# Grouped nine-tap convolution, conditioned shift, sign-matrix product, scaled residual add

A Trainium2 kernel in raw Bass, and a series of changes to it. Each change is traced through the code, then its result is given.

The kernel works through sixteen image pairs as eight doubles, with `x` passing through the twelve slots of `x_nat`. The scalar, vector and Pool engines rearrange the pairs into `x_phase`, and DMAs on the sync, scalar and Pool queues carry them on into `x_blk`; the tensor engine convolves it with `toeplitz` weights into the three `ps_conv` banks, and the vector engine adds a conditioned shift on the way out. The result is split into high and low parts (`hi`, `lo`) and multiplied by sign matrices held in `signs`: eight plain products for the first double, seven combined products per later double. The vector engine adds the scaled sums into `x_nat`, and the sync engine stores them. Explicit semaphores, many of them counted per double, order every crossing between engines and DMA queues.

## The inputs

The reference program's inputs, by name, type and shape:

~~~text
x: float32 [32, 64, 1024]
cond_128: float32 [32, 128]
fside_S_0: float32 [64]
L0_cond_weight: float32 [64, 16, 9]
L0_cond_c_weight: float32 [64, 128]
L0_ffn_kernel: bool [1024, 1024]
L0_ffn_scale: float32 []
~~~

## The kernel

This version passes the check below.

~~~python
import concourse.bass as bass
from concourse import mybir
from contextlib import ExitStack
F32 = mybir.dt.float32
F32R = mybir.dt.float32r
ALU = mybir.AluOpType
ACT = mybir.ActivationFunctionType
P = 128
N, C, L = 32, 64, 1024
TAPS, PAD, GROUPS = 9, 4, 4
CG = C // GROUPS
B = P // CG
M = L // B
K = M // 2
PITCH = 136
BLK_PITCH = 136
PAIRS = N * C // P
DOUBLES = PAIRS // 2
SLOTS = 12
NG = 2 * GROUPS
KH = B // 2
D = 128
BANK = 512
FH = L // BANK
PIECE = BANK // 2
WARM = 14, 2
T = 2 * B
FIRST_BLOCKS = {("ACT", 0): (2, 3), ("SP", 0): (0, 1), ("POOL", 1): (4, 5), ("SP", 1): (6,), ("ACT", 1): (7,)}
FIRST_ORDER = (2, 0, 3, 1), (4, 6, 5, 7)
EARLY = 8
Q_SPLIT = 5
PLAIN = (("A12", "B21", "A"), ("A12", "B22", "B"), ("A22", "B21", "C"), ("A22", "B22", "E"), ("A11", "B11", "A"),
         ("A11", "B12", "B"), ("A21", "B11", "C"), ("A21", "B12", "E"))
CONV_AFTER = {4: 0, 6: 1}
PLAIN_SUMS = {"A": (0, 0), "B": (0, 1), "C": (1, 0), "E": (1, 1)}
PLAIN_BANK = {"P2": "B", "P1": "A", "P5": "C"}
PLAIN_DONE = {"A": 5, "B": 6, "C": 7, "E": 8}
OPERANDS = "A11", "A12", "S1", "S2", "S3", "S4", "A22"
SPLITS = {"A": ("A11", "A12"), "S12": ("S1", "S2"), "S34": ("S3", "S4"), "A22": ("A22",)}
SPLIT_OF = {k: of for of, ks in SPLITS.items() for k in ks}
PRODUCTS = "P1", "P2", "P3", "P4", "P5", "P6", "P7"
OPERAND_OF = {"P1": "A11", "P2": "A12", "P3": "S4", "P4": "A22", "P5": "S1", "P6": "S2", "P7": "S3"}
PRODUCT_OF = {operand: name for name, operand in OPERAND_OF.items()}
SIGNS_OF = {"P1": "B11", "P2": "B21", "P3": "B22", "P4": "T4", "P5": "T1", "P6": "T2", "P7": "T3"}
SUMS = {"C11_P2": (0, 0, "B"), "C11_P1": (0, 0, "A"), "C12_A": (0, 1, "A"), "C22_C": (1, 1, "C"),
        "C22_A": (1, 1, "A"), "C12_C": (0, 1, "C"), "C21_A": (1, 0, "A")}
PRODUCT_READ = {"C11_P2": "P2", "C11_P1": "P1", "C12_A": "P6", "C22_C": "P5", "C22_A": "P7", "C12_C": "P3",
                "C21_A": "P4"}
def conv_product_kernel(nc, x, cond, bias, weight, c_weight, w_bool, scale, shift_dram, out):
    x_pairs = x.rearrange("(j a) c l -> j (a c) l", a=2)
    out_pairs = out.rearrange("(j a) c l -> j (a c) l", a=2)
    ctx = ExitStack()
    with ctx:
        def sb(name, shape, dt=F32):
            return ctx.enter_context(nc.sbuf_tensor(name, shape, dt))
        def ps(name, shape):
            return ctx.enter_context(nc.psum_tensor(name, shape, F32))
        def sem(name):
            return ctx.enter_context(nc.semaphore(name))
        x_phase = [sb(f"x_phase{s}", [P, B, PITCH]) for s in range(2)]
        x_blk = [sb(f"x_blk{s}", [P, NG, BLK_PITCH]) for s in range(2)]
        y_two = [sb(f"y_two{r}", [P, 2, B, C]) for r in range(2)]
        y_sum = [sb(f"y_sum{r}", [P, 2, B, C]) for r in range(2)]
        sums = sb("sums", [P, 4, KH, 2, C])
        s_sum = {k: sums[:, n] for n, k in enumerate(("S1", "S2", "S3", "S4"))}
        hi_all = sb("hi", [P, len(OPERANDS), KH, P], F32R)
        lo_all = sb("lo", [P, len(OPERANDS), KH, P], F32R)
        hi = {k: hi_all[:, n] for n, k in enumerate(OPERANDS)}
        lo = {k: lo_all[:, n] for n, k in enumerate(OPERANDS)}
        hi["A21"], lo["A21"] = hi["S4"], lo["S4"]
        x_nat = sb("x_nat", [P, SLOTS, PAD + L + PAD])
        ident = sb("ident", [C, C])
        w_bytes = sb("w_bytes", [P, B, L], mybir.dt.uint8)
        signs = {k: sb(f"sign_{k}", [P, KH, BANK], F32R) for k in ("B11", "B21", "B22", "T1", "T2", "T3", "T4")}
        signs["B12"] = signs["T4"]
        set_0 = sb("set_0", [P, 3 * K * NG])
        set_1 = w_bytes[:, :, :].rearrange("p u f -> p (u f)").bitcast(F32)[:, 0:3 * K * NG]
        dif = [of[:, 0:2 * K * NG].rearrange("p (e b k) -> p e b k", e=2, b=NG) for of in (set_0[:, :], set_1)]
        odd = [of[:, 2 * K * NG:3 * K * NG].rearrange("p (b k) -> p b k", b=NG) for of in (set_0[:, :], set_1)]
        taps_nat = sb("taps_nat", [C, CG, TAPS])
        taps_exp = sums[0:C].rearrange("o k u a c -> o (k u a c)").rearrange("o (t c q) -> o t c q", t=T, c=CG)
        toeplitz = sb("toeplitz", [P, 3, GROUPS, B, CG])
        warm = sb("warm", [P, BANK], mybir.dt.bfloat16)
        cond_nat = sb("cond_nat", [N, D])
        cw_nat = sb("cw_nat", [C, D])
        cond_t = sb("cond_t", [D, N])
        cw_t = sb("cw_t", [D, C])
        bias_rows = sb("bias_rows", [N, C])
        ones = sb("ones", [N, P])
        early_rows = sb("early_rows", [N, EARLY, C])
        act_warm = sb("act_warm", [C, 1])
        shift_rows = sb("shift_rows", [N, C])
        shift_0 = sb("shift_0", [P, EARLY, C])
        shift = sb("shift", [P, PAIRS, C])
        scale_col = sb("scale_col", [P, 1])
        scale2_col = sb("scale2_col", [P, 1])
        ps_conv = ps("ps_conv", [P, 3, GROUPS, B, CG])
        bank = {k: ps(f"ps_{k}", [P, BANK])[:, :] for k in ("A", "B", "C")}
        ps_toep = ps("ps_toep", [P, 2, B, C])
        ps_last = ps_toep.rearrange("r s u o -> r s (u o)")
        bank["E"] = ps_last[:, 0]
        ps_small = ps_conv[:, 2].rearrange("d g u o -> d (g u o)")
        ps_cond = ps_small[:, 0:N]
        ps_cw = ps_small[:, N:N + C]
        ps_ctx = bank["B"][0:N, 0:C]
        ps_early = bank["C"][:, 0:EARLY * C]
        taps_in, small_in, bias_in, scale_in, shift_in, warm_ok = map(
            sem, ("taps_in", "small_in", "bias_in", "scale_in", "shift_in", "warm_ok"))
        table_ok, ones_ok, rows_ok = sem("table_ok"), sem("ones_ok"), sem("rows_ok")
        w_in = [sem(f"w_in{half}") for half in range(2)]
        x_first = [sem(f"x_first{j}") for j in range(4)]
        x_in = [sem(f"x_in{s}") for s in range(2)]
        blk_first = [[sem(f"blk_first{r}_{a}") for a in range(NG)] for r in range(2)]
        blk_in = [[sem(f"blk_in{s}_{h}") for h in range(2)] for s in range(2)]
        blk_early = sem("blk_early")
        y_in = [sem(f"y_in{s}") for s in range(2)]
        ident_zero, ident_ok, taps_zero, pads_ok, scale_ok, early_done, early_ok = map(
            sem, ("ident_zero", "ident_ok", "taps_zero", "pads_ok", "scale_ok", "early_done", "early_ok"))
        exp_ok, toep_done, toep_ok, small_done, small_ok, ctx_done, shift_ok, shift_out = map(
            sem, ("exp_ok", "toep_done", "toep_ok", "small_done", "small_ok", "ctx_done", "shift_ok", "shift_out"))
        both_ok = sem("both_ok")
        sign_ok = {k: sem(f"sign_ok_{k}") for k in signs}
        conv_done = [sem(f"conv_done{r}") for r in range(2)]
        y_ok = sem("y_ok")
        hi_0 = {k: sem(f"hi_0_{k}") for k in ("A11", "A12", "A21", "A22")}
        lo_0 = {k: sem(f"lo_0_{k}") for k in hi_0}
        plain_done, plain_summed = sem("plain_done"), {k: sem(f"plain_summed_{k}") for k in PLAIN_SUMS}
        phase_ok = [sem(f"phase_ok{r}") for r in range(2)]
        dif_ok = [sem(f"dif_ok{r}") for r in range(2)]
        odd_ok = [sem(f"odd_ok{r}") for r in range(2)]
        m_done = [sem(f"m{n + 1}_done") for n in range(3)]
        mid_ok, y_even_ok, y_odd_ok = map(sem, ("mid_ok", "y_even_ok", "y_odd_ok"))
        s_ok = {k: sem(f"ok_{k}") for k in s_sum}
        hi_ok = {k: sem(f"hi_ok_{k}") for k in SPLITS}
        lo_ok = {k: sem(f"lo_ok_{k}") for k in SPLITS}
        done = {k: sem(f"done_{k}") for k in PRODUCTS}
        summed = {k: sem(f"summed_{k}") for k in SUMS}
        tail_done, tail_ok = sem("tail_done"), sem("tail_ok")
        stored = [sem(f"stored{j}") for j in range(PAIRS)]
        block = ctx.enter_context(nc.Block())
        def runs(d, ahead):
            return d + ahead // 2 < DOUBLES
        def last(d):
            return d == DOUBLES - 1
        def order(d, r):
            return 2 * (d - 2) + r
        def line(d, r, lo_, hi_):
            return x_nat[:, (2 * d + r) % SLOTS, lo_:hi_]
        def row(ap, d, r):
            return ap[2 * d + r]
        def columns(f):
            return PAD + f * BANK, PAD + (f + 1) * BANK
        def wait_blocks(eng, d, r, h):
            if d == 0:
                for a in FIRST_ORDER[h]:
                    eng.wait_ge(blk_first[r][a], 16)
            elif (d, r, h) == (1, 0, 1):
                eng.wait_ge(blk_early, 16 * GROUPS)
            else:
                eng.wait_ge(blk_in[r][h], 16 * GROUPS * (d - 1 if (r, h) == (0, 1) else d))
        def to_block(eng, r, a, landed):
            i, g = a // GROUPS, a % GROUPS
            eng.dma_start(x_blk[r][:, 2 * g + i, 0:M + 1], x_phase[r][a * CG:(a + 1) * CG, :, 0:M + 1]
                          ).then_inc(landed, 16)
        def first_blocks(eng, of, r):
            eng.wait_ge(phase_ok[r], B)
            for h in range(2):
                for a in FIRST_BLOCKS.get((of, h), ()):
                    to_block(eng, r, a, blk_first[r][a])
        def first_phases(copy, q):
            return copy(x_phase[0][:, q, 0:M + 1], x_nat[:, 0, :].rearrange("r (m q) -> r q m", q=B)[:, q])
        def expand_taps(copy, lo_, hi_):
            flat_taps = sums[0:C].rearrange("o k u a c -> o (k u a c)")
            start = flat_taps[:, B - 1 + lo_ * (P - 1):]
            skewed = bass.AP(start.tensor, start.offset, [start.ap[0], [P - 1, hi_ - lo_], [P, TAPS], [B, CG]])
            return copy(skewed, taps_nat[:, :, :].rearrange("o c k -> o k c").unsqueeze(1)
                        .to_broadcast([C, hi_ - lo_, TAPS, CG]))
        def toeplitz_of(copy, s):
            return copy(toeplitz[:, s].rearrange("r g u o -> r u g o"),
                        ps_toep[:, s].rearrange("r u (g o) -> r u g o", g=GROUPS))
        def signs_in(eng, half):
            rows = slice(half * KH, (half + 1) * KH)
            eng.dma_start(w_bytes[:, rows, :], w_bool.rearrange("(m p) f -> m p f", p=B)[:, rows, :]).then_inc(w_in[half], 16)
        def operand(k):
            if k in s_sum:
                return s_sum[k]
            half = slice(0, KH) if k in ("A11", "A21") else slice(KH, B)
            return y_sum[int(k[1]) - 1][:, :, half, :].rearrange("m i u c -> m u i c")
        def group(k):
            if k == "A":
                return y_sum[0][:, :, :, :].rearrange("m i u c -> m u i c")
            if k in ("S12", "S34"):
                n = 0 if k == "S12" else 2
                return sums[:, n:n + 2].rearrange("m n u i c -> m (n u i c)")
            return operand(k)
        def parts(of, k):
            n = OPERANDS.index(SPLITS[k][0])
            both = of[:, n:n + len(SPLITS[k])]
            if k in ("S12", "S34"):
                return both.rearrange("m n u c -> m (n u c)")
            return both.rearrange("m n u (i c) -> m (n u) i c", i=2)
        def images(ap):
            return ap.rearrange("m u (i c) -> m u i c", i=2)
        @block.sync
        def _(sp):
            def load(d, r, landed):
                if 2 * d + r >= SLOTS:
                    sp.wait_ge(stored[2 * d + r - SLOTS], 16)
                sp.dma_start(line(d, r, PAD, PAD + L), row(x_pairs, d, r)).then_inc(landed, 16)
            def to_blocks(d, r):
                if d < 3:
                    sp.wait_ge(conv_done[r], 2 * d)
                else:
                    sp.wait_ge(dif_ok[r], 2 * (d - 2))
                    sp.wait_ge(odd_ok[r], d - 2)
                sp.wait_ge(phase_ok[r], B * (d + 1))
                for a in range(NG):
                    to_block(sp, r, a, blk_in[r][a // GROUPS])
            def store(d, r):
                if d == 0:
                    for k, (of, f) in PLAIN_SUMS.items():
                        if of == r:
                            sp.wait_ge(plain_summed[k], 1)
                else:
                    for k, (of, f, b) in SUMS.items():
                        if of == r and not (last(d) and k == "C21_A"):
                            sp.wait_ge(summed[k], d)
                sp.dma_start(row(out_pairs, d, r), line(d, r, PAD, PAD + L)).then_inc(stored[2 * d + r], 16)
            def store_last(d):
                for k in ("C22_C", "C22_A"):
                    sp.wait_ge(summed[k], d)
                sp.dma_start(out_pairs[2 * d + 1][:, BANK:L], line(d, 1, *columns(1))).then_inc(stored[2 * d + 1], 16)
                for piece in range(2):
                    sp.wait_ge(tail_ok, piece + 2)
                    c = piece * PIECE
                    sp.dma_start(out_pairs[2 * d + 1][:, c:c + PIECE], line(d, 1, PAD + c, PAD + c + PIECE)
                                 ).then_inc(stored[2 * d + 1], 16)
            def step(d):
                if runs(d, 4):
                    to_blocks(d + 2, 0)
                    load(d + 3, 0, x_in[0]) if runs(d, 6) else None
                    to_blocks(d + 2, 1)
                    load(d + 3, 1, x_in[1]) if runs(d, 6) else None
                store(d, 0)
                if last(d):
                    store_last(d)
                else:
                    store(d, 1)
            load(0, 0, x_first[0])
            load(0, 1, x_first[1])
            signs_in(sp, 0)
            first_blocks(sp, "SP", 0)
            first_blocks(sp, "SP", 1)
            load(1, 0, x_first[2])
            signs_in(sp, 1)
            load(1, 1, x_first[3])
            sp.wait_ge(conv_done[0], 2)
            sp.wait_ge(phase_ok[0], 2 * B)
            for a in range(GROUPS):
                to_block(sp, 0, a, blk_in[0][0])
            load(2, 0, x_in[0])
            to_blocks(1, 1)
            load(2, 1, x_in[1])
            for d in range(DOUBLES):
                step(d)
            for j in range(PAIRS - 1):
                sp.wait_ge(stored[j], 16)
            sp.wait_ge(stored[PAIRS - 1], 16 * 3)
        @block.gpsimd
        def _(pool):
            pool.dma_start(bias_rows[:, :], bias.to_broadcast([N, C])).then_inc(bias_in, 16)
            nc.gpsimd.memset(ident[:, :], 0.0).then_inc(ident_zero, 1)
            pool.wait_ge(ident_zero, 1)
            nc.gpsimd.affine_select(out=ident[:, :], in_=ident[:, :], compare_op=ALU.not_equal, fill=1.0,
                                    base=0, pattern=[[-1, C]], channel_multiplier=1).then_inc(ident_ok, 1)
            nc.gpsimd.memset(ones[:, :], 1.0).then_inc(ones_ok, 1)
            nc.gpsimd.memset(x_nat[:, :, 0:PAD], 0.0).then_inc(pads_ok, 1)
            nc.gpsimd.memset(x_nat[:, :, PAD + L:PAD + L + PAD], 0.0).then_inc(pads_ok, 1)
            pool.dma_start(scale_col[:, :], scale.to_broadcast([P, 1])).then_inc(scale_in, 16)
            first_blocks(pool, "POOL", 0)
            first_blocks(pool, "POOL", 1)
            shift_by_image = shift_dram.rearrange("a (i j o) -> (a i) j o", i=2, j=PAIRS)
            pool.wait_ge(shift_ok, 1)
            pool.dma_start(shift_by_image.rearrange("i j o -> j i o"), shift_rows[:, :]).then_inc(shift_out, 16)
            pool.wait_ge(x_first[2], 16)
            for h in range(2):
                wait_blocks(pool, 0, 0, h)
            nc.gpsimd.tensor_copy(x_phase[0][:, :, 0:M + 1],
                                  x_nat[:, 2, :].rearrange("r (m q) -> r q m", q=B)).then_inc(phase_ok[0], B)
            pool.wait_ge(conv_done[0], 2)
            pool.wait_ge(phase_ok[0], 2 * B)
            for a in range(GROUPS, NG):
                to_block(pool, 0, a, blk_early)
            pool.wait_ge(shift_out, 16)
            for i in range(2):
                pool.dma_start(shift[i * K:(i + 1) * K].rearrange("p j o -> p (j o)"),
                               shift_by_image[i:i + 1].rearrange("i j o -> i (j o)").to_broadcast([K, PAIRS * C])
                               ).then_inc(shift_in, 16)
            def differences(d, r):
                if d > 2:
                    pool.wait_ge(m_done[0], order(d - 1, r) + 1)
                    pool.wait_ge(m_done[2], order(d - 1, r) + 1)
                elif r == 1:
                    for k in ("B11", "B12", "B21", "B22", "T3"):
                        pool.wait_ge(sign_ok[k], KH)
                for h in range(2):
                    wait_blocks(pool, d, r, h)
                if r == 1:
                    pool.wait_ge(s_ok["S4"], d - 1)
                for e in range(2):
                    nc.gpsimd.tensor_tensor(dif[r][:, e], x_blk[r][:, :, e:e + M:2], x_blk[r][:, :, e + 1:e + 1 + M:2][:, :, 0:K],
                                            ALU.subtract).then_inc(dif_ok[r], 1)
            for d in range(2, DOUBLES):
                for r in range(2):
                    differences(d, r)
        @block.scalar
        def _(act):
            act.dma_start(taps_nat[:, :, :], weight).then_inc(taps_in, 16)
            act.dma_start(cond_nat[:, :], cond).then_inc(small_in, 16)
            act.dma_start(cw_nat[:, :], c_weight).then_inc(small_in, 16)
            act.wait_ge(ident_ok, 1)
            nc.scalar.copy(act_warm[:, :], ident[:, 0:1]).then_inc(table_ok, 1)
            act.wait_ge(pads_ok, 2)
            act.wait_ge(x_first[0], 16)
            first_phases(nc.scalar.copy, slice(Q_SPLIT, B)).then_inc(phase_ok[0], B - Q_SPLIT)
            first_blocks(act, "ACT", 0)
            act.wait_ge(toep_done, 1)
            toeplitz_of(nc.scalar.copy, 0).then_inc(toep_ok, 1)
            first_blocks(act, "ACT", 1)
            def sign(k):
                rows = 0 if k[1] == "2" else KH
                f = int(k[2]) - 1
                nc.scalar.activation(signs[k][:, :, :], w_bytes[:, rows:rows + KH, f * BANK:(f + 1) * BANK],
                                     ACT.Copy, bias=-0.5, scale=1.0).then_inc(sign_ok[k], KH)
            def to_phases(d, r):
                if d == 1:
                    act.wait_ge(x_first[2 + r], 16)
                else:
                    act.wait_ge(x_in[r], 16 * (d - 1))
                for h in range(2):
                    wait_blocks(act, d - 1, r, h)
                nc.scalar.copy(x_phase[r][:, :, 0:M + 1],
                               line(d, r, 0, PAD + L + PAD).rearrange("r (m q) -> r q m", q=B)).then_inc(phase_ok[r], B)
            def odd_blocks(d, r):
                if d > 2:
                    act.wait_ge(m_done[1], order(d - 1, r) + 1)
                elif r == 1:
                    for k in ("B11", "B12", "B21", "B22", "T3"):
                        act.wait_ge(sign_ok[k], KH)
                for h in range(2):
                    wait_blocks(act, d, r, h)
                nc.scalar.copy(odd[r], x_blk[r][:, :, 1:1 + M:2]).then_inc(odd_ok[r], 1)
            def to_parity(d, r):
                act.wait_ge(lo_ok["A" if r == 0 else "A22"], d - 1)
                for k in (("S2", "S3", "S4") if r == 0 else ("S1", "S3")):
                    act.wait_ge(s_ok[k], d - 1)
                for p, made in ((0, y_even_ok), (1, y_odd_ok)):
                    act.wait_ge(made, order(d, r) + 1)
                    for i in range(2):
                        act.dma_start(y_sum[r][p::2, i], y_two[r][i * K:(i + 1) * K, p]).then_inc(y_in[r], 16)
            def high_0(k):
                act.wait_ge(y_ok, 3 if k == "A12" else 4 * int(k[1]))
                nc.scalar.copy(images(hi[k]), operand(k)).then_inc(hi_0[k], 1)
            def high_part(k, d):
                if k in ("S12", "S34"):
                    for part in SPLITS[k]:
                        act.wait_ge(s_ok[part], d)
                elif d == 1:
                    act.wait_ge(y_ok, 12 if k == "A" else 16)
                else:
                    act.wait_ge(y_in[0 if k == "A" else 1], 16 * 4 * (d - 1))
                if d > 1:
                    for part in SPLITS[k]:
                        act.wait_ge(done[PRODUCT_OF[part]], d - 1)
                else:
                    act.wait_ge(plain_done, {"A": 6, "S12": 1, "S34": 8, "A22": 4}[k])
                nc.scalar.copy(parts(hi_all, k), group(k)).then_inc(hi_ok[k], 1)
            def step(d):
                high_part("A22", d)
                if runs(d, 2) and d > 1:
                    odd_blocks(d + 1, 0)
                high_part("S34", d)
                if runs(d, 2):
                    odd_blocks(d + 1, 1)
                if runs(d, 4):
                    to_phases(d + 2, 0)
                    to_phases(d + 2, 1)
                if runs(d, 2):
                    to_parity(d + 1, 0)
                    to_parity(d + 1, 1)
                    high_part("A", d + 1)
                    high_part("S12", d + 1)
            def first_double():
                act.wait_ge(w_in[0], 16)
                sign("B21")
                sign("B22")
                high_0("A12")
                high_0("A22")
                high_0("A11")
                act.wait_ge(w_in[1], 16)
                sign("B11")
                to_phases(1, 1)
                sign("B12")
                high_0("A21")
                to_phases(2, 0)
                high_part("A", 1)
                to_phases(2, 1)
                high_part("S12", 1)
                odd_blocks(2, 0)
            first_double()
            for d in range(1, DOUBLES):
                step(d)
        @block.vector
        def _(dve):
            nc.vector.memset(warm[:, :], 0.0).then_inc(warm_ok, 1)
            nc.vector.memset(taps_exp, 0.0).then_inc(taps_zero, 1)
            dve.wait_ge(pads_ok, 2)
            dve.wait_ge(x_first[0], 16)
            first_phases(nc.vector.tensor_copy, slice(0, Q_SPLIT)).then_inc(phase_ok[0], Q_SPLIT)
            dve.wait_ge(taps_zero, 1)
            dve.wait_ge(taps_in, 16)
            for half in range(2):
                expand_taps(nc.vector.tensor_copy, half * B // 2, (half + 1) * B // 2).then_inc(exp_ok, 1)
            dve.wait_ge(x_first[1], 16)
            nc.vector.tensor_copy(x_phase[1][:, :, 0:M + 1],
                                  x_nat[:, 1, :].rearrange("r (m q) -> r q m", q=B)).then_inc(phase_ok[1], B)
            dve.wait_ge(toep_done, 2)
            toeplitz_of(nc.vector.tensor_copy, 1).then_inc(toep_ok, 1)
            dve.wait_ge(small_done, 2)
            nc.vector.tensor_copy(cond_t[:, :], ps_cond).then_inc(small_ok, 1)
            nc.vector.tensor_copy(cw_t[:, :], ps_cw).then_inc(small_ok, 1)
            dve.wait_ge(ctx_done, 1)
            dve.wait_ge(bias_in, 16)
            nc.vector.tensor_tensor(shift_rows[:, :], ps_ctx, bias_rows[:, :], ALU.add).then_inc(shift_ok, 1)
            dve.wait_ge(shift_ok, 1)
            dve.wait_ge(ident_ok, 1)
            nc.vector.tensor_tensor(early_rows[:, :, :], shift_rows[:, :].unsqueeze(1).to_broadcast([N, EARLY, C]),
                                    ident[0:N, 0:EARLY].unsqueeze(2).to_broadcast([N, EARLY, C]), ALU.mult
                                    ).then_inc(rows_ok, 1)
            dve.wait_ge(early_done, 1)
            nc.vector.tensor_copy(shift_0[:, :, :].rearrange("m n o -> m (n o)"), ps_early).then_inc(early_ok, 1)
            def sign_sums(k, left, op, right, u=slice(0, KH)):
                nc.vector.tensor_tensor(signs[k][:, u, :], left, right, op).then_inc(sign_ok[k], u.stop - u.start)
            def plain(k, u=slice(0, KH)):
                return signs[k][:, u, :].bitcast(F32)
            def add_shift(d, r, i):
                dve.wait_ge(conv_done[r], 2 * d + i + 1)
                if i == 0:
                    dve.wait_ge(early_ok, 1)
                if d == 1 and i == 0:
                    for k in (("A11", "A12") if r == 0 else ("A21", "A22")):
                        dve.wait_ge(lo_0[k], 1)
                pieces = [(slice(0, B), 2)]
                if (d, r, i) == (0, 0, 1):
                    pieces = [(slice(KH, B), 1), (slice(0, KH), 1)]
                for u, halves in pieces:
                    nc.vector.tensor_tensor(
                        y_sum[r][:, i, u].rearrange("m u (g o) -> m g u o", g=GROUPS), ps_conv[:, i, :, u],
                        shift_0[:, 4 * d + 2 * r + i].rearrange("m (g o) -> m g o", g=GROUPS).unsqueeze(2)
                        .to_broadcast([P, GROUPS, u.stop - u.start, CG]), ALU.add).then_inc(y_ok, halves)
            def low_0(k):
                dve.wait_ge(hi_0[k], 1)
                nc.vector.tensor_tensor(images(lo[k]), operand(k), images(hi[k]).bitcast(F32), ALU.subtract
                                        ).then_inc(lo_0[k], 1)
            def fast_y(d, r):
                n = order(d, r)
                even, uneven = (y_two[r][:, p].rearrange("m u (g o) -> m g u o", g=GROUPS) for p in range(2))
                dve.wait_ge(m_done[1], n + 1)
                dve.wait_ge(shift_in, 32)
                if d > 2:
                    dve.wait_ge(y_in[r], 16 * 4 * (d - 2))
                nc.vector.tensor_tensor(uneven, ps_conv[:, 1],
                                        shift[:, 2 * d + r].rearrange("m (g o) -> m g o", g=GROUPS).unsqueeze(2)
                                        .to_broadcast([P, GROUPS, B, CG]), ALU.add).then_inc(mid_ok, 1)
                dve.wait_ge(mid_ok, n + 1)
                dve.wait_ge(m_done[0], n + 1)
                nc.vector.tensor_tensor(even, ps_conv[:, 0], uneven, ALU.add).then_inc(y_even_ok, 1)
                dve.wait_ge(m_done[2], n + 1)
                nc.vector.tensor_tensor(uneven, uneven, ps_conv[:, 2], ALU.subtract).then_inc(y_odd_ok, 1)
            def combine(k, d):
                left, op, right = {"S1": ("A21", ALU.add, "A22"), "S2": ("S1", ALU.subtract, "A11"),
                                   "S3": ("A11", ALU.subtract, "A21"), "S4": ("A12", ALU.subtract, "S2")}[k]
                if d == 1:
                    dve.wait_ge(toep_done, 2)
                if k in ("S1", "S3"):
                    if d == 1:
                        dve.wait_ge(y_ok, 16)
                    else:
                        for r in range(2):
                            dve.wait_ge(y_in[r], 16 * 4 * (d - 1))
                if d > 1:
                    dve.wait_ge(lo_ok[SPLIT_OF[k]], d - 1)
                for part in (left, right):
                    if part in s_ok:
                        dve.wait_ge(s_ok[part], d)
                nc.vector.tensor_tensor(operand(k), operand(left), operand(right), op).then_inc(s_ok[k], 1)
            def low_part(k, d):
                dve.wait_ge(hi_ok[k], d)
                if d > 1:
                    for part in SPLITS[k]:
                        dve.wait_ge(done[PRODUCT_OF[part]], d - 1)
                else:
                    dve.wait_ge(plain_done, {"A": 6, "S12": 1, "S34": 8, "A22": 4}[k])
                nc.vector.tensor_tensor(parts(lo_all, k), group(k), parts(hi_all, k).bitcast(F32), ALU.subtract
                                        ).then_inc(lo_ok[k], 1)
            def sum_up(k, d):
                r, f, b = SUMS[k]
                dve.wait_ge(done[PRODUCT_READ[k]], d)
                before = {"C11_P1": "C11_P2", "C22_A": "C22_C", "C12_C": "C12_A"}.get(k)
                if before:
                    dve.wait_ge(summed[before], d)
                there = line(d, r, *columns(f))
                nc.vector.scalar_tensor_tensor(there, bank[b], scale2_col[:, :], there,
                                               ALU.mult, ALU.add).then_inc(summed[k], 1)
            def finish_last(d):
                dve.wait_ge(done["P7"], d)
                there = line(d, 1, *columns(0))
                nc.vector.scalar_tensor_tensor(there, bank["A"], scale2_col[:, :], there,
                                               ALU.mult, ALU.add).then_inc(tail_ok, 1)
                dve.wait_ge(tail_ok, 1)
                for piece in range(2):
                    c = PAD + piece * PIECE
                    dve.wait_ge(tail_done, piece + 1)
                    there = line(d, 1, c, c + PIECE)
                    nc.vector.scalar_tensor_tensor(there, ps_last[:, piece, 0:PIECE], scale2_col[:, :], there,
                                                   ALU.mult, ALU.add).then_inc(tail_ok, 1)
            def plain_sum(b):
                r, f = PLAIN_SUMS[b]
                dve.wait_ge(plain_done, PLAIN_DONE[b])
                there = line(0, r, *columns(f))
                nc.vector.scalar_tensor_tensor(there, bank[b], scale2_col[:, :], there, ALU.mult, ALU.add
                                               ).then_inc(plain_summed[b], 1)
            def first_double():
                LOW, HIGH = slice(0, KH // 2), slice(KH // 2, KH)
                add_shift(0, 0, 0)
                add_shift(0, 0, 1)
                low_0("A12")
                add_shift(0, 1, 0)
                add_shift(0, 1, 1)
                dve.wait_ge(scale_in, 16)
                nc.vector.tensor_scalar(scale2_col[:, :], scale_col[:, :], 2.0, 0.0, ALU.mult, ALU.add
                                        ).then_inc(scale_ok, 1)
                low_0("A22")
                low_0("A11")
                for half in range(2):
                    dve.wait_ge(w_in[half], 16)
                sign_sums("T3", w_bytes[:, 0:KH, BANK:L], ALU.subtract, w_bytes[:, KH:B, BANK:L])
                dve.wait_ge(toep_ok, 2)
                nc.vector.tensor_tensor(toeplitz[:, 2], toeplitz[:, 0], toeplitz[:, 1], ALU.add).then_inc(both_ok, 1)
                low_0("A21")
                dve.wait_ge(sign_ok["T3"], KH)
                dve.wait_ge(sign_ok["B11"], KH)
                sign_sums("T2", plain("T3"), ALU.add, plain("B11"))
                dve.wait_ge(scale_ok, 1)
                plain_sum("A")
                dve.wait_ge(sign_ok["T2"], KH)
                dve.wait_ge(sign_ok["B22"], KH)
                sign_sums("T1", plain("B22", LOW), ALU.subtract, plain("T2", LOW), LOW)
                add_shift(1, 0, 0)
                sign_sums("T1", plain("B22", HIGH), ALU.subtract, plain("T2", HIGH), HIGH)
                add_shift(1, 0, 1)
                plain_sum("B")
                plain_sum("C")
                low_part("A", 1)
                add_shift(1, 1, 0)
                add_shift(1, 1, 1)
                for k in s_sum:
                    combine(k, 1)
                plain_sum("E")
                low_part("S12", 1)
            def last_signs(u):
                dve.wait_ge(sign_ok["B21"], KH)
                dve.wait_ge(plain_done, len(PLAIN))
                sign_sums("T4", plain("B21", u), ALU.subtract, plain("T2", u), u)
            def step(d):
                if d > 1:
                    sum_up("C21_A", d - 1)
                    combine("S3", d)
                    low_part("S12", d)
                    combine("S4", d)
                sum_up("C11_P2", d)
                sum_up("C11_P1", d)
                if runs(d, 2):
                    fast_y(d + 1, 0)
                low_part("A22", d)
                if runs(d, 2):
                    fast_y(d + 1, 1)
                if d == 1:
                    last_signs(slice(0, KH // 2))
                if last(d):
                    low_part("S34", d)
                    for k in ("C22_C", "C12_A", "C12_C", "C22_A"):
                        sum_up(k, d)
                    finish_last(d)
                else:
                    sum_up("C12_A", d)
                    low_part("S34", d)
                    if d == 1:
                        last_signs(slice(KH // 2, KH))
                    sum_up("C22_C", d)
                    sum_up("C22_A", d)
                    low_part("A", d + 1)
                    combine("S1", d + 1)
                    sum_up("C12_C", d)
                    combine("S2", d + 1)
            first_double()
            for d in range(1, DOUBLES):
                step(d)
        @block.tensor
        def _(pe):
            def keep_busy(count):
                for _ in range(count):
                    nc.tensor.matmul(bank["A"], warm[:, 0:P], warm[:, :], start=True, stop=True)
            pe.wait_ge(warm_ok, 1)
            keep_busy(WARM[0])
            pe.wait_ge(ident_ok, 1)
            pe.wait_ge(exp_ok, 2)
            for s in range(2):
                for u in range(B):
                    now = nc.tensor.transpose(ps_toep[:, s, u], taps_exp[:, B * s + u].rearrange("o c q -> o (c q)"),
                                              ident[:, :])
                now.then_inc(toep_done, 1)
            pe.wait_ge(small_in, 32)
            nc.tensor.transpose(ps_cond, cond_nat[:, :], ident[0:N, 0:N]).then_inc(small_done, 1)
            nc.tensor.transpose(ps_cw, cw_nat[:, :], ident[:, :]).then_inc(small_done, 1)
            keep_busy(WARM[1])
            def contexts():
                pe.wait_ge(small_ok, 2)
                nc.tensor.matmul(ps_ctx, cond_t[:, :], cw_t[:, :], start=True, stop=True).then_inc(ctx_done, 1)
            def early_shift():
                pe.wait_ge(ones_ok, 1)
                pe.wait_ge(rows_ok, 1)
                nc.tensor.matmul(ps_early, ones[:, :], early_rows[:, :, :].rearrange("k n o -> k (n o)"),
                                 start=True, stop=True).then_inc(early_done, 1)
            def conv(d, r):
                for h in range(2):
                    if d > 0:
                        wait_blocks(pe, d, r, h)
                    if r == 1 or d > 0:
                        pe.wait_ge(y_ok, 8 * d + 4 * r + 2 * h - 2)
                    for a in FIRST_ORDER[h]:
                        g = a - h * GROUPS
                        if d == 0:
                            pe.wait_ge(blk_first[r][a], 16)
                        for s in range(2):
                            now = nc.tensor.matmul(ps_conv[:, h, g].rearrange("m u o -> m (u o)"),
                                                   x_blk[r][:, 2 * g + h, s:s + M],
                                                   toeplitz[:, s, g].rearrange("r u o -> r (u o)"),
                                                   start=(s == 0), stop=(s == 1))
                        if (d, r, h, a) == (0, 0, 0, FIRST_ORDER[0][0]):
                            contexts()
                        if (d, r, h, a) == (0, 0, 1, FIRST_ORDER[1][0]):
                            early_shift()
                    now.then_inc(conv_done[r], 1)
            def fast_conv(d, r):
                n = order(d, r)
                if n == 0:
                    pe.wait_ge(y_ok, 16)
                    pe.wait_ge(both_ok, 1)
                for m, taps, read in ((1, 2, mid_ok), (0, 0, y_even_ok), (2, 1, y_odd_ok)):
                    if n:
                        pe.wait_ge(read, n)
                    if m == 1:
                        pe.wait_ge(odd_ok[r], d - 1)
                    else:
                        pe.wait_ge(dif_ok[r], 2 * (d - 2) + (1 if m == 0 else 2))
                    for g in range(GROUPS):
                        both = slice(2 * g, 2 * g + 2)
                        of = odd[r][:, both] if m == 1 else dif[r][:, m // 2, both]
                        now = nc.tensor.matmul(ps_conv[:, m, g].rearrange("m u o -> m (u o)"),
                                               of.rearrange("r b k -> r (b k)"),
                                               toeplitz[:, taps, g].rearrange("r u o -> r (u o)"), start=True, stop=True)
                    now.then_inc(m_done[m], 1)
            def product(k, d, dest, start, stop, free=None, before=0, c=0, signal=None):
                of = OPERAND_OF[k]
                pe.wait_ge(hi_ok[SPLIT_OF[of]], d)
                if free and (before or d > 1):
                    pe.wait_ge(summed[free], d - 1 + before)
                if d == 1 and k in PLAIN_BANK:
                    pe.wait_ge(plain_summed[PLAIN_BANK[k]], 1)
                if d == 1:
                    pe.wait_ge(sign_ok[SIGNS_OF[k]], KH)
                for part in (hi, lo):
                    if part is lo:
                        pe.wait_ge(lo_ok[SPLIT_OF[of]], d)
                    for u in range(KH):
                        now = nc.tensor.matmul(dest, part[of][:, u, :],
                                               signs[SIGNS_OF[k]][:, KH - 1 - u, c:c + dest.shape[-1]],
                                               start=start and u == 0 and part is hi,
                                               stop=stop and u == KH - 1 and part is lo, skip_group_check=True)
                now.then_inc(signal if signal else done[k], 1)
            def first_double():
                for n, (of, k, b) in enumerate(PLAIN):
                    pe.wait_ge(hi_0[of], 1)
                    pe.wait_ge(sign_ok[k], KH)
                    opens = n < 4
                    for part in (hi, lo):
                        if part is lo:
                            pe.wait_ge(lo_0[of], 1)
                        for u in range(KH):
                            now = nc.tensor.matmul(bank[b], part[of][:, u, :], signs[k][:, KH - 1 - u, :],
                                                   start=opens and u == 0 and part is hi,
                                                   stop=not opens and u == KH - 1 and part is lo, skip_group_check=True)
                    now.then_inc(plain_done, 1)
                    if n in CONV_AFTER:
                        conv(1, CONV_AFTER[n])
            def step(d):
                product("P2", d, bank["B"], True, True, "C11_P2")
                product("P1", d, bank["A"], True, False, "C21_A")
                if runs(d, 2):
                    fast_conv(d + 1, 0)
                    fast_conv(d + 1, 1)
                if last(d):
                    product("P5", d, bank["C"], True, False, "C12_C")
                    product("P6", d, bank["A"], False, False, "C11_P1", 1)
                    product("P3", d, bank["C"], False, True, "C22_C", 1)
                    product("P7", d, bank["A"], False, False, "C12_A", 1)
                else:
                    product("P6", d, bank["A"], False, False, "C11_P1", 1)
                    product("P5", d, bank["C"], True, False, "C12_C")
                    product("P7", d, bank["A"], False, False, "C12_A", 1)
                    product("P3", d, bank["C"], False, True, "C22_C", 1)
                if last(d):
                    pe.wait_ge(plain_summed["E"], 1)
                    for piece in range(2):
                        product("P4", d, ps_last[:, piece, 0:PIECE], True, True, None, 0, piece * PIECE, tail_done)
                else:
                    product("P4", d, bank["A"], False, True, "C22_A", 1)
            pe.wait_ge(toep_ok, 2)
            conv(0, 0)
            conv(0, 1)
            first_double()
            for d in range(1, DOUBLES):
                step(d)
    return nc
def kernel(x, cond_128, fside_S_0, L0_cond_weight, L0_cond_c_weight, L0_ffn_kernel, L0_ffn_scale):
    import numpy as np
    import concourse.bacc as bacc
    from concourse.bass_utils import run_bass_kernel_spmd
    nc = bacc.Bacc("TRN2", target_bir_lowering=False, num_devices=1)
    arrays = {
        "x": np.ascontiguousarray(x),
        "cond": np.ascontiguousarray(cond_128),
        "bias": np.ascontiguousarray(fside_S_0).reshape(1, C),
        "weight": np.ascontiguousarray(L0_cond_weight),
        "c_weight": np.ascontiguousarray(L0_cond_c_weight),
        "w_bool": np.ascontiguousarray(L0_ffn_kernel),
        "scale": np.ascontiguousarray(L0_ffn_scale).reshape(1, 1),
    }
    args = [nc.dram_tensor(name, a.shape, mybir.dt.from_np(a.dtype), kind="ExternalInput").ap()
            for name, a in arrays.items()]
    shift_dram = nc.dram_tensor("shift_dram", (1, N * C), F32, kind="Internal").ap()
    out = nc.dram_tensor("out", (N, C, L), F32, kind="ExternalOutput").ap()
    conv_product_kernel(nc, *args, shift_dram, out)
    r = run_bass_kernel_spmd(nc, [arrays], core_ids=[0])
    return r.results[0]["out"]
~~~

## The check

Each version is built for the chip and then run in the instruction-level simulator with its race detector on. The run must end, and the outputs must be finite and agree with the reference within bounds. A version can fail by a data race (a PSUM bank conflict among them), a semaphore race, a deadlock, NaN or inf, wrong values, a read of memory that it has not written, or a refusal by the build. The simulator fills memory that was never written with NaN and refuses most reads of bytes that still belong to an earlier tile.

## Change 1, to the kernel above

~~~diff
--- before.py
+++ after.py
@@ -405,8 +405,8 @@
                 to_phases(2, 0)
                 high_part("A", 1)
                 to_phases(2, 1)
+                odd_blocks(2, 0)
                 high_part("S12", 1)
-                odd_blocks(2, 0)
             first_double()
             for d in range(1, DOUBLES):
                 step(d)
@@ -438,7 +438,7 @@
                                     ident[0:N, 0:EARLY].unsqueeze(2).to_broadcast([N, EARLY, C]), ALU.mult
                                     ).then_inc(rows_ok, 1)
             dve.wait_ge(early_done, 1)
-            nc.vector.tensor_copy(shift_0[:, :, :].rearrange("m n o -> m (n o)"), ps_early).then_inc(early_ok, 1)
+            nc.vector.tensor_copy(shift_0[:, 0:EARLY].rearrange("m n o -> m (n o)"), ps_early).then_inc(early_ok, 1)
             def sign_sums(k, left, op, right, u=slice(0, KH)):
                 nc.vector.tensor_tensor(signs[k][:, u, :], left, right, op).then_inc(sign_ok[k], u.stop - u.start)
             def plain(k, u=slice(0, KH)):
~~~

The change moves the scalar engine's `odd_blocks(2, 0)` ahead of `high_part("S12", 1)` and writes the `early_ok` copy's destination as `shift_0[:, 0:EARLY]`. Two things are to be checked: whether the `blk_in` counts that `odd_blocks(2, 0)` awaits can be reached without `hi_ok["S12"]`, and whether `shift_0[:, 0:EARLY]` covers every row that `add_shift` reads.

With d = 2 and r = 0, `odd_blocks(2, 0)` takes neither the `m_done` nor the `sign_ok` branch. Its `wait_blocks` calls await `blk_in[0][0]` at 128 and `blk_in[0][1]` at 64. The sync engine's four `to_block(sp, 0, a, blk_in[0][0])` calls add 64, and `to_blocks(2, 0)` in its `step(0)` adds 64 to each. That call awaits `conv_done[0]` at 4 and `phase_ok[0]` at 24; the last 8 of the 24 come from `to_phases(2, 0)`, earlier on the scalar engine. `conv(1, 0)` follows the fifth plain product, so it stands behind waits on `hi_0`, `lo_0`, `sign_ok`, the blocks of pair 2 and `y_ok` up to 8. `hi_ok["S12"]` at 1 is awaited only by `low_part("S12", 1)`, last in the vector engine's `first_double`, and by products of `step(1)`. No circle forms, and `odd[0]` lies in `set_0`, which `high_part` never touches.

`EARLY` is 8 and `shift_0` is `[P, EARLY, C]`, so `shift_0[:, 0:EARLY]` names all 8 rows, filled from 512 columns of `ps_early`. `add_shift` reads row 4d + 2r + i with each index 0 or 1, so rows 0 to 7, all covered.

Verdict: it passes the check.

Result: the version passed the check.

## Change 2, to the kernel above

~~~diff
--- before.py
+++ after.py
@@ -578,14 +578,19 @@
                     combine("S3", d)
                     low_part("S12", d)
                     combine("S4", d)
-                sum_up("C11_P2", d)
-                sum_up("C11_P1", d)
+                if d > 1:
+                    sum_up("C11_P2", d)
+                    sum_up("C11_P1", d)
                 if runs(d, 2):
                     fast_y(d + 1, 0)
+                if d == 1:
+                    sum_up("C11_P2", d)
+                    sum_up("C11_P1", d)
                 low_part("A22", d)
                 if runs(d, 2):
                     fast_y(d + 1, 1)
                 if d == 1:
+                    plain_sum("E")
                     last_signs(slice(0, KH // 2))
                 if last(d):
                     low_part("S34", d)
@@ -595,9 +600,9 @@
                 else:
                     sum_up("C12_A", d)
                     low_part("S34", d)
+                    sum_up("C22_C", d)
                     if d == 1:
                         last_signs(slice(KH // 2, KH))
-                    sum_up("C22_C", d)
                     sum_up("C22_A", d)
                     low_part("A", d + 1)
                     combine("S1", d + 1)
@@ -614,9 +619,11 @@
             pe.wait_ge(warm_ok, 1)
             keep_busy(WARM[0])
             pe.wait_ge(ident_ok, 1)
-            pe.wait_ge(exp_ok, 2)
+            pe.wait_ge(exp_ok, 1)
             for s in range(2):
                 for u in range(B):
+                    if (s, u) == (0, B // 2):
+                        pe.wait_ge(exp_ok, 2)
                     now = nc.tensor.transpose(ps_toep[:, s, u], taps_exp[:, B * s + u].rearrange("o c q -> o (c q)"),
                                               ident[:, :])
                 now.then_inc(toep_done, 1)
~~~

The change reorders the vector engine's work in `step(1)`, placing a `plain_sum("E")` call there, and splits the tensor engine's `exp_ok` wait in two. Two things are to be checked: whether the first `B // 2` transposes read only `taps_exp` entries complete at `exp_ok` 1, and whether `plain_sum("E")` adds its bank into `x_nat` exactly once in the whole program.

`expand_taps` writes flat position 7 + 127t + 128k + 8c, which is entry t + k of `taps_exp`. The first half has t = 0 to 3 and touches entries 0 to 11; the second has t = 4 to 7 and touches entries 4 to 15. The first four transposes read entries 0 to 3, complete at `exp_ok` 1, and the wait at `(0, B // 2)` covers the rest. This place holds.

`plain_sum("E")` now stands both in `first_double` and in `step(1)`. The first call raises `plain_summed["E"]` to 1. The sync engine's `store(0, 1)` waits for exactly that 1 and starts a DMA reading all of `line(0, 1, PAD, PAD + L)`. The second call waits only for `plain_done` at 8, already reached, and writes `columns(1)` of the same `x_nat` slot. The vector engine never waits on `stored[1]`, so this write races the store's read.

Bank `E` is still unchanged, so the second call also adds it a second time. That could show only when outputs are compared; the race arises at the write itself.

Verdict: it fails with a data race.

Result: the version failed with a data race.

~~~text
RaceCondition: Single-core race (core 0)
WRITE(x_nat) without proper synchronization with prior op READ(x_nat) that updates stored1 to 16, but this WRITE only waited on stored1 >= 0. The prior op is SDMA packets on HWDGE queue of SP (qSPDynamicHW) engines 0,1,2,3,4,5,6,7,8,9,10,11,12,13,14,15 (#45 on engine 0).
Prior Instruction I-111 :  SP DMACopy wait:S[plain_summed_E]>=1 out=[dt.float32@out_set+131072:[[1024, 128], [1, 1024]]] in=[dt.float32@x_nat_set+1036:[[12384, 128], [1, 1024]]] queue=qSPDynamicHW mode=Copy oob_is_err=True cce_op=AluOpType.bypass single_packet=False ant_dge_precooked=True  update:S[stored1]+=16
[cut]
~~~

## Change 3, to the kernel above

~~~diff
--- before.py
+++ after.py
@@ -585,8 +585,6 @@
                 low_part("A22", d)
                 if runs(d, 2):
                     fast_y(d + 1, 1)
-                if d == 1:
-                    last_signs(slice(0, KH // 2))
                 if last(d):
                     low_part("S34", d)
                     for k in ("C22_C", "C12_A", "C12_C", "C22_A"):
@@ -595,8 +593,6 @@
                 else:
                     sum_up("C12_A", d)
                     low_part("S34", d)
-                    if d == 1:
-                        last_signs(slice(KH // 2, KH))
                     sum_up("C22_C", d)
                     sum_up("C22_A", d)
                     low_part("A", d + 1)
@@ -614,9 +610,11 @@
             pe.wait_ge(warm_ok, 1)
             keep_busy(WARM[0])
             pe.wait_ge(ident_ok, 1)
-            pe.wait_ge(exp_ok, 2)
+            pe.wait_ge(exp_ok, 1)
             for s in range(2):
                 for u in range(B):
+                    if (s, u) == (0, B // 2):
+                        pe.wait_ge(exp_ok, 2)
                     now = nc.tensor.transpose(ps_toep[:, s, u], taps_exp[:, B * s + u].rearrange("o c q -> o (c q)"),
                                               ident[:, :])
                 now.then_inc(toep_done, 1)
@@ -636,8 +634,8 @@
                 for h in range(2):
                     if d > 0:
                         wait_blocks(pe, d, r, h)
-                    if r == 1 or d > 0:
-                        pe.wait_ge(y_ok, 8 * d + 4 * r + 2 * h - 2)
+                    if (d, r, h) == (0, 1, 1):
+                        pe.wait_ge(y_ok, 2)
                     for a in FIRST_ORDER[h]:
                         g = a - h * GROUPS
                         if d == 0:
~~~

The change removes both `last_signs` calls from the vector engine's `step`, splits the `exp_ok` wait, and replaces the `y_ok` waits in `conv` with a single one. Two things are to be checked: whether each `conv` half overwrites its `ps_conv` bank only after `add_shift` has read it, and whether `sign_ok["T4"]` reaches the `KH` that product `P4` awaits.

`conv(0, 0)` fills `ps_conv[:, 0]` and `ps_conv[:, 1]`, and `conv(0, 1)` writes the same two banks. `add_shift(0, 0, 0)` reads bank 0 and raises `y_ok` to 2; `add_shift(0, 0, 1)` reads bank 1 and raises it to 4. The removed formula gave 2 and 4 for the halves of `conv(0, 1)`. The new condition holds only for `(0, 1, 1)`, so half `(0, 1, 0)` waits on `blk_first[1][a]` alone. Those blocks depend on `phase_ok[1]`, which the vector engine raises before any `add_shift`.

The tensor engine can therefore rewrite bank 0 while the vector engine, past `conv_done[0]` 1 and `early_ok`, is reading it. The Trainium skill's PSUM page says the hardware does not arbitrate such a collision and reads return wrong data, so a chip is harmed too. Half `(0, 1, 1)` also waits for 2 where bank 1 needs 4.

Only `last_signs` raised `sign_ok["T4"]`, two rows per call. It now stays 0 against the 4 that `P4` awaits, which would hang `step(1)`. `conv(0, 1)` runs before any product, so the bank conflict is met first.

Verdict: it fails with a data race.

Result: the version failed with a data race.

~~~text
PsumBankConflict: PSUM bank conflict (core 0): DVE READ(ps_conv) and the earlier PE WRITE(ps_conv) both use PSUM bank 0, partitions 0-31, and nothing orders them: the earlier instruction is PE instruction #59 and engine DVE is only synchronized with PE instructions through #46. Two engines may not access one 2048-byte PSUM bank within the same 32-partition quadrant at the same time, reads included and whether or not their bytes overlap (here partitions 0-127 on PE and 0-127 on DVE): the bank is one single-ported RAM per partition and the hardware does not arbitrate. On trn2 the NEFF runs to completion and NRT reports TRAINIUM_NC_ERROR_TYPE_PSUM_COLLISION (NRT_EXEC_COMPLETED_WITH_ERR, code 1004), a colliding read can return corrupted data and a colliding Activation or DVE write is mostly dropped; measured for every pairing of a PE write, an Activation read or write and a DVE read or write in one block, clean across quadrants and across banks. Order the two with a semaphore wait, or put them on different banks. (neuron-cc's scheduler fences such pairs, in a pass concourse does not run; Tile serializes the accesses to each PSUM bank.)
[cut]
~~~

## Change 4, to the kernel above

This one passes the check and is taken as given; a later change starts from it.

~~~diff
--- before.py
+++ after.py
@@ -116,6 +116,7 @@
         y_in = [sem(f"y_in{s}") for s in range(2)]
         ident_zero, ident_ok, taps_zero, pads_ok, scale_ok, early_done, early_ok = map(
             sem, ("ident_zero", "ident_ok", "taps_zero", "pads_ok", "scale_ok", "early_done", "early_ok"))
+        next_in = sem("next_in")
         exp_ok, toep_done, toep_ok, small_done, small_ok, ctx_done, shift_ok, shift_out = map(
             sem, ("exp_ok", "toep_done", "toep_ok", "small_done", "small_ok", "ctx_done", "shift_ok", "shift_out"))
         both_ok = sem("both_ok")
@@ -150,6 +151,8 @@
             return ap[2 * d + r]
         def columns(f):
             return PAD + f * BANK, PAD + (f + 1) * BANK
+        def part(d, r, i):
+            return ps_conv[:, (4 * d + 2 * r + i) % 3]
         def wait_blocks(eng, d, r, h):
             if d == 0:
                 for a in FIRST_ORDER[h]:
~~~

## Change 5, on top of change 4

~~~diff
--- before.py
+++ after.py
@@ -27,7 +27,7 @@
 T = 2 * B
 FIRST_BLOCKS = {("ACT", 0): (2, 3), ("SP", 0): (0, 1), ("POOL", 1): (4, 5), ("SP", 1): (6,), ("ACT", 1): (7,)}
 FIRST_ORDER = (2, 0, 3, 1), (4, 6, 5, 7)
-EARLY = 8
+EARLY = 4
 Q_SPLIT = 5
 PLAIN = (("A12", "B21", "A"), ("A12", "B22", "B"), ("A22", "B21", "C"), ("A22", "B22", "E"), ("A11", "B11", "A"),
          ("A11", "B12", "B"), ("A21", "B11", "C"), ("A21", "B12", "E"))
@@ -70,6 +70,7 @@
         hi["A21"], lo["A21"] = hi["S4"], lo["S4"]
         x_nat = sb("x_nat", [P, SLOTS, PAD + L + PAD])
         ident = sb("ident", [C, C])
+        offset = sb("offset", [P, 32])
         w_bytes = sb("w_bytes", [P, B, L], mybir.dt.uint8)
         signs = {k: sb(f"sign_{k}", [P, KH, BANK], F32R) for k in ("B11", "B21", "B22", "T1", "T2", "T3", "T4")}
         signs["B12"] = signs["T4"]
@@ -90,7 +91,7 @@
         early_rows = sb("early_rows", [N, EARLY, C])
         act_warm = sb("act_warm", [C, 1])
         shift_rows = sb("shift_rows", [N, C])
-        shift_0 = sb("shift_0", [P, EARLY, C])
+        shift_0 = sb("shift_0", [P, 2 * EARLY, C])
         shift = sb("shift", [P, PAIRS, C])
         scale_col = sb("scale_col", [P, 1])
         scale2_col = sb("scale2_col", [P, 1])
@@ -296,6 +297,9 @@
                 to_block(pool, 0, a, blk_early)
             pool.wait_ge(shift_out, 16)
             for i in range(2):
+                pool.dma_start(shift_0[:, EARLY + i:2 * EARLY:2],
+                               shift_by_image[i:i + 1, 2:4].to_broadcast([P, 2, C])).then_inc(next_in, 16)
+            for i in range(2):
                 pool.dma_start(shift[i * K:(i + 1) * K].rearrange("p j o -> p (j o)"),
                                shift_by_image[i:i + 1].rearrange("i j o -> i (j o)").to_broadcast([K, PAIRS * C])
                                ).then_inc(shift_in, 16)
@@ -441,15 +445,17 @@
                                     ident[0:N, 0:EARLY].unsqueeze(2).to_broadcast([N, EARLY, C]), ALU.mult
                                     ).then_inc(rows_ok, 1)
             dve.wait_ge(early_done, 1)
-            nc.vector.tensor_copy(shift_0[:, :, :].rearrange("m n o -> m (n o)"), ps_early).then_inc(early_ok, 1)
+            nc.vector.tensor_copy(shift_0[:, 0:EARLY].rearrange("m n o -> m (n o)"), ps_early).then_inc(early_ok, 1)
             def sign_sums(k, left, op, right, u=slice(0, KH)):
                 nc.vector.tensor_tensor(signs[k][:, u, :], left, right, op).then_inc(sign_ok[k], u.stop - u.start)
             def plain(k, u=slice(0, KH)):
                 return signs[k][:, u, :].bitcast(F32)
             def add_shift(d, r, i):
                 dve.wait_ge(conv_done[r], 2 * d + i + 1)
-                if i == 0:
+                if i == 0 and d == 0:
                     dve.wait_ge(early_ok, 1)
+                elif i == 0:
+                    dve.wait_ge(next_in, 32)
                 if d == 1 and i == 0:
                     for k in (("A11", "A12") if r == 0 else ("A21", "A22")):
                         dve.wait_ge(lo_0[k], 1)
@@ -458,7 +464,7 @@
                     pieces = [(slice(KH, B), 1), (slice(0, KH), 1)]
                 for u, halves in pieces:
                     nc.vector.tensor_tensor(
-                        y_sum[r][:, i, u].rearrange("m u (g o) -> m g u o", g=GROUPS), ps_conv[:, i, :, u],
+                        y_sum[r][:, i, u].rearrange("m u (g o) -> m g u o", g=GROUPS), part(d, r, i)[:, :, u],
                         shift_0[:, 4 * d + 2 * r + i].rearrange("m (g o) -> m g o", g=GROUPS).unsqueeze(2)
                         .to_broadcast([P, GROUPS, u.stop - u.start, CG]), ALU.add).then_inc(y_ok, halves)
             def low_0(k):
@@ -569,7 +575,6 @@
                 add_shift(1, 1, 1)
                 for k in s_sum:
                     combine(k, 1)
-                plain_sum("E")
                 low_part("S12", 1)
             def last_signs(u):
                 dve.wait_ge(sign_ok["B21"], KH)
@@ -581,10 +586,14 @@
                     combine("S3", d)
                     low_part("S12", d)
                     combine("S4", d)
-                sum_up("C11_P2", d)
-                sum_up("C11_P1", d)
+                if d > 1:
+                    sum_up("C11_P2", d)
+                    sum_up("C11_P1", d)
                 if runs(d, 2):
                     fast_y(d + 1, 0)
+                if d == 1:
+                    sum_up("C11_P2", d)
+                    sum_up("C11_P1", d)
                 low_part("A22", d)
                 if runs(d, 2):
                     fast_y(d + 1, 1)
@@ -598,10 +607,12 @@
                 else:
                     sum_up("C12_A", d)
                     low_part("S34", d)
+                    sum_up("C22_C", d)
                     if d == 1:
                         last_signs(slice(KH // 2, KH))
-                    sum_up("C22_C", d)
                     sum_up("C22_A", d)
+                    if d == 1:
+                        plain_sum("E")
                     low_part("A", d + 1)
                     combine("S1", d + 1)
                     sum_up("C12_C", d)
@@ -617,9 +628,11 @@
             pe.wait_ge(warm_ok, 1)
             keep_busy(WARM[0])
             pe.wait_ge(ident_ok, 1)
-            pe.wait_ge(exp_ok, 2)
+            pe.wait_ge(exp_ok, 1)
             for s in range(2):
                 for u in range(B):
+                    if (s, u) == (0, B // 2):
+                        pe.wait_ge(exp_ok, 2)
                     now = nc.tensor.transpose(ps_toep[:, s, u], taps_exp[:, B * s + u].rearrange("o c q -> o (c q)"),
                                               ident[:, :])
                 now.then_inc(toep_done, 1)
@@ -639,14 +652,14 @@
                 for h in range(2):
                     if d > 0:
                         wait_blocks(pe, d, r, h)
-                    if r == 1 or d > 0:
-                        pe.wait_ge(y_ok, 8 * d + 4 * r + 2 * h - 2)
+                    if 4 * d + 2 * r + h > 2:
+                        pe.wait_ge(y_ok, 2 * (4 * d + 2 * r + h - 2))
                     for a in FIRST_ORDER[h]:
                         g = a - h * GROUPS
                         if d == 0:
                             pe.wait_ge(blk_first[r][a], 16)
                         for s in range(2):
-                            now = nc.tensor.matmul(ps_conv[:, h, g].rearrange("m u o -> m (u o)"),
+                            now = nc.tensor.matmul(part(d, r, h)[:, g].rearrange("m u o -> m (u o)"),
                                                    x_blk[r][:, 2 * g + h, s:s + M],
                                                    toeplitz[:, s, g].rearrange("r u o -> r (u o)"),
                                                    start=(s == 0), stop=(s == 1))
~~~

The change rotates early convolutions through three `ps_conv` banks, loads `shift_0` rows 4 to 7 by DMA, splits the `exp_ok` wait and delays `plain_sum("E")`. Two things are to be checked: whether `y_ok` and `small_ok` guarantee that a bank's last reader finished before `conv` rewrites it, and whether `next_in` at 32 guarantees the rows that `add_shift(1, r, i)` reads.

`part` gives half n = 4d + 2r + i bank n % 3, so half n reuses the bank of half n - 3. `add_shift` takes the halves in order and adds 2 to `y_ok` for each, so 2(n - 2) means half n - 3 has been read. The waits for n = 3 to 7 are 2, 4, 6, 8 and 10, exactly that. Half 2 takes bank 2, which held `ps_cond` and `ps_cw`; their copies raise `small_ok` to 2, and `contexts()` awaits it inside `conv(0, 0)`.

After `shift_out`, two DMAs write rows 4 and 6, then 5 and 7, of `shift_0`, from pairs 2 and 3. Each adds 16, so 32 means both landed in full. `add_shift(1, r, i)` reads row 4 + 2r + i; the i = 0 call waits for 32 and i = 1 follows it. Rows 0 to 3 stay under `early_ok`.

The first four transposes read entries 0 to 3, which of the two `expand_taps` calls only the first writes. `plain_sum("E")` is called once, and `store(0, 1)` awaits it behind `to_blocks(2, 1)`, so the `x_blk` data for `fast_conv(2, r)` is already queued.

Verdict: it passes the check.

Result: the version passed the check.

## Change 6, on top of change 5

~~~diff
--- before.py
+++ after.py
@@ -245,10 +245,12 @@
                     load(d + 3, 0, x_in[0]) if runs(d, 6) else None
                     to_blocks(d + 2, 1)
                     load(d + 3, 1, x_in[1]) if runs(d, 6) else None
+                if d == 1:
+                    store(0, 1)
                 store(d, 0)
                 if last(d):
                     store_last(d)
-                else:
+                elif d > 0:
                     store(d, 1)
             load(0, 0, x_first[0])
             load(0, 1, x_first[1])
@@ -412,8 +414,8 @@
                 to_phases(2, 0)
                 high_part("A", 1)
                 to_phases(2, 1)
+                odd_blocks(2, 0)
                 high_part("S12", 1)
-                odd_blocks(2, 0)
             first_double()
             for d in range(1, DOUBLES):
                 step(d)
@@ -598,6 +600,7 @@
                 if runs(d, 2):
                     fast_y(d + 1, 1)
                 if d == 1:
+                    plain_sum("E")
                     last_signs(slice(0, KH // 2))
                 if last(d):
                     low_part("S34", d)
@@ -611,8 +614,6 @@
                     if d == 1:
                         last_signs(slice(KH // 2, KH))
                     sum_up("C22_A", d)
-                    if d == 1:
-                        plain_sum("E")
                     low_part("A", d + 1)
                     combine("S1", d + 1)
                     sum_up("C12_C", d)
~~~

The change moves `store(0, 1)` into the sync engine's `step(1)`, `odd_blocks(2, 0)` ahead of `high_part("S12", 1)`, and `plain_sum("E")` ahead of `last_signs`. Two things are to be checked: whether `store(0, 1)` runs exactly once, before its `x_nat` slot is reloaded, and whether the `blk_in` counts that `odd_blocks(2, 0)` awaits can be reached without `hi_ok["S12"]`.

In the sync engine's `step(0)`, `elif d > 0:` skips the second store; `if d == 1:` issues `store(0, 1)` once. Its slot 1 is reloaded by `load(6, 1)`, since 13 % 12 = 1, issued in `step(3)` after waiting `stored[1]` at 16. The store awaits `plain_summed["C"]` and `plain_summed["E"]`. The single `plain_sum("E")` follows `fast_y(2, 1)`, whose convolution reads `dif` and `odd` data made from blocks queued by `to_blocks(2, r)` in `step(0)`. The `to_blocks(3, r)` calls ahead of the store need `dif_ok` 2, `odd_ok` 1 and the last 8 of `phase_ok` 32 from Pool and the scalar engine, neither of which awaits that store. No circle forms.

`odd_blocks(2, 0)` awaits `blk_in[0][0]` at 128 and `blk_in[0][1]` at 64. The sync prologue gives the first 64, and `to_blocks(2, 0)` gives 64 to each after `conv_done[0]` 4 and `phase_ok[0]` 24. `to_phases(2, 0)` precedes on the scalar engine. `conv(1, 0)` awaits `y_ok` 4 and 6 behind five plain products, none using `S1` or `S2`. All counts arrive without `hi_ok["S12"]`.

Verdict: it passes the check.

Result: the version passed the check.

## Change 7, on top of change 5

~~~diff
--- before.py
+++ after.py
@@ -628,11 +628,9 @@
             pe.wait_ge(warm_ok, 1)
             keep_busy(WARM[0])
             pe.wait_ge(ident_ok, 1)
-            pe.wait_ge(exp_ok, 1)
             for s in range(2):
+                pe.wait_ge(exp_ok, s + 1)
                 for u in range(B):
-                    if (s, u) == (0, B // 2):
-                        pe.wait_ge(exp_ok, 2)
                     now = nc.tensor.transpose(ps_toep[:, s, u], taps_exp[:, B * s + u].rearrange("o c q -> o (c q)"),
                                               ident[:, :])
                 now.then_inc(toep_done, 1)
~~~

The change makes the tensor engine wait for `exp_ok` at `s + 1` before each group of `B` transposes, in place of waits before the first transpose and at `(0, B // 2)`. Two things are to be checked: whether `exp_ok` at 2 covers everything the `s = 1` transposes read, and whether all `s = 0` transposes read only `taps_exp` entries complete at `exp_ok` 1.

`expand_taps` writes flat position 7 + 127t + 128k + 8c, equal to 128(t + k) + 8c + 7 - t, so tap k of row t lands in entry t + k of `taps_exp`. The first call has t = 0 to 3 and touches entries 0 to 11. The second has t = 4 to 7 and touches entries 4 to 15. The `s = 1` transposes read entries 8 to 15, and `exp_ok` at 2 means both calls are complete. That place holds.

The `s = 0` transposes read entries 0 to 7 after `exp_ok` at 1 alone. Entries 0 to 3 belong only to the first call. Entry 4 spans positions 512 to 639, and the second call starts at 7 + 4 * 127 = 515, inside it.

The vector engine finishes the first call and raises `exp_ok` to 1. The tensor engine transposes entries 0 to 3 and goes straight on to entry 4, while the second call may still be writing `sums`. The wait for 2 stands only ahead of `s = 1`, so the read of entry 4 races that write, and a chip could transpose missing taps too.

Verdict: it fails with a data race.

Result: the version failed with a data race.

~~~text
RaceCondition: Single-core race (core 0)
READ(sums) without proper synchronization with prior op WRITE(sums) which is DVE instruction #5, but this READ is only synchronized with DVE instructions through #4.
Prior Instruction I-819 : DVE TensorCopy out=[dt.float32@sums_set+515:[[2048, 64], [127, 4], [8, 144]]] in=[dt.float32@taps_nat_set:[[144, 64], [0, 4], [1, 9], [9, 16]]]  update:S[exp_ok]++1
Current Instruction I-1348 :  PE Matmult out=[dt.float32@ps_toep_set+256:[[1024, 128], [1, 64]]] in=[dt.float32@ident_set:[[64, 64], [1, 64]], dt.float32@sums_set+512:[[2048, 64], [1, 128]]] start_tensor_calc=True stop_tensor_calc=True is_transpose=True tile_size=(64, 128) tile_position=(0, 0) 
~~~
